# A change to a kernel

A Trainium2 kernel in raw Bass. Each change is traced through the code before it is run; then its result is given, and at the end why.

## The inputs

The reference program's inputs, by name, type and shape:

~~~text
x: float32 [8, 512, 512]
ctx_1024: float32 [8, 512, 512]
g_xattn: float32 [1]
g_ffn: float32 [1]
L0_xattn_Wq: float32 [512, 512]
L0_xattn_bq: float32 [512]
L0_xattn_Wk: float32 [512, 512]
L0_xattn_bk: float32 [512]
L0_xattn_Wv: float32 [512, 512]
L0_xattn_bv: float32 [512]
L0_xattn_Wo: float32 [512, 512]
L0_xattn_bo: float32 [512]
L0_xattn_w1: float32 [64, 3]
L0_xattn_b1: float32 [64]
L0_xattn_w2: float32 [64, 64]
L0_xattn_b2: float32 [64]
L0_xattn_w3: float32 [1, 64]
L0_xattn_b3: float32 [1]
L0_ffn_w1: float32 [2048, 512]
L0_ffn_w2: float32 [512, 2048]
~~~

## The kernel

This version passes the check below. Parts that the changes do not touch are left out, as marked.

~~~python
import math
from contextlib import ExitStack
import concourse.bass as bass
from concourse import mybir
F32 = mybir.dt.float32
F16 = mybir.dt.float16
F8 = mybir.dt.float8e4
ALU = mybir.AluOpType
ACT = mybir.ActivationFunctionType
AX = mybir.AxisListType
P = 128
B, S, D = 8, 512, 512
H, DK = 16, 32
HID = 2048
DH = 64
T = S // P
C = D // P
KC = HID // P
NB = HID // S
G4 = P // DK
EPS = 1e-5
WSCALE = 64.0
QSCALE = 1.0 / math.sqrt(DK)
LOG_T_MIN, LOG_T_MAX = math.log(0.1), math.log(10.0)
SHIFT = 3 * DK
MAGIC = float(3 * 2 ** 22 + 0x6600)
# ... lines 27 to 43 stand in the diff
    def __add__(self, n):
        return Turn(self.step, self.first + n)
# ... lines 46 to 49 left out
class Waits:
# ... lines 51 to 59 left out
        if value.step not in self.fresh:
# ... lines 61 to 66 left out
    def stand(self):
        if self.turn is not None and self.fresh:
            self.eng.sem_inc(self.stood, 1)
# ... lines 70 to 79 stand in the diff
            uses += some(f"turn{t}", 2)
# ... lines 81 to 98 left out
def mm_use(i, stage, k=0):
    if isinstance(i, int) and not 1 <= i <= 6:
        n = STARTS[i] + USES[i][stage, k]
        return n % MM, n // MM
    n = STARTS[1] + USES[1][stage, k]
    return n % MM, (i - 1) * (USES_ALL // MM) + n // MM
def nth(b, per, k):
    return (b + 1) * per + k
class Chain:
    def __init__(self, waits, sem, per, b):
        self.waits, self.sem, self.per, self.base, self.n = waits, sem, per, nth(b, per, 0), 0
# ... lines 110 to 129 left out
def flamingo_kernel(nc, x, ctxT, g_xattn, g_ffn, WqT, bq, WkT, bk, WvT, bv, WoT, bo,
                    w1T, b1, w2T, b2, w3T, b3, f1T, f2T, out):
    with ExitStack() as ctx:
        def sb(name, shape, dt=F32):
            return ctx.enter_context(nc.sbuf_tensor(name, shape, dt))
        def sem(name):
            return ctx.enter_context(nc.semaphore(name))
        qst = [sb(f"qst{p}", [P, H, S], F16) for p in range(2)]
        kst = [sb(f"kst{p}", [P, H, S], F16) for p in range(2)]
        vbuf = [sb(f"vbuf{p}", [P, T, D]) for p in range(2)]
        w_hi = {n: sb(f"w{n}_hi", [P, C, D], F16) for n in "kvqo"}
        w_lo = {n: sb(f"w{n}_lo", [P, C, D], F16) for n in "kvqo"}
        f1 = sb("f1", [P, C, HID], F8)
        f2 = sb("f2", [P, KC, D], F8)
        region1 = sb("region1", [P, 2, T * S])
# ... lines 145 to 149 left out
        region2 = sb("region2", [P, 6, S])
# ... lines 151 to 162 left out
        xT = region4[:, :].bitcast(F16).rearrange("p (l c n) -> p l c n", l=2, c=C)
# ... lines 164 to 167 left out
        c_hi = sb("c_hi", [P, C, S], F16)
        c_lo = sb("c_lo", [P, C, S], F16)
        xres = sb("xres", [P, T, D])
# ... lines 171 to 178 stand in the diff
        ones16 = sb("ones16", [P, P], F16)
# ... lines 180 to 182 left out
        bqk = sb("bqk", [P, 2, C])
# ... lines 184 to 190 left out
        gates = sb("gates", [P, 2])
        tg = sb("tg", [P, 2])
# ... lines 193 to 196 left out
        whalf = sb("whalf", [P, 2, 2])
# ... lines 198 to 201 left out
        zwide = sb("zwide", [P, S // DK])
# ... lines 203 to 208 stand in the diff
        hid1 = sb("hid1", [DH, H])
# ... lines 210 to 228 left out
        mm_ps = b_ps + [o_ps, z_ps]
        mm_16 = [m[:, :].bitcast(F16).rearrange("p (c n) -> p c n", n=P) for m in mm_ps]
        small_in, bqk_in, ident_in = sem("small_in"), sem("bqk_in"), sem("ident_in")
# ... lines 232 to 238 stand in the diff
        qst_in, kst_in, mrow_in = sem("qst_in"), sem("kst_in"), sem("mrow_in")
# ... lines 240 to 246 stand in the diff
        per = {}
# ... lines 248 to 277 left out
        x_lo_done = per_batch("x_lo_done", T)
        c_half = per_batch("c_half", C)
        c_done = per_batch("c_done", C)
        qk_done = per_batch("qk_done", 2 * C)
        qk_lo_done = per_batch("qk_lo_done", 2 * C)
# ... lines 283 to 288 left out
        hq_done = per_batch("hq_done", T)
# ... lines 290 to 296 stand in the diff
            return range(first, first + dense[point])
        def set_tiles(i, s):
# ... lines 299 to 305 stand in the diff
            sp_waits = Waits(sp, stood)
            def at(b):
                return b if isinstance(b, int) else sp_waits.turn * b.step + b.first
            def load_x(b, n):
                if n < 2:
                    sp_waits.wait_ge(c_done, nth(b, C, C - 1 + n))
                else:
                    sp_waits.wait_ge(x_lo_done, nth(b, T, n - 1))
                t = X_ORDER[n]
                sp.dma_start(cin[:, n % 2, :], x[at(b), t * P:(t + 1) * P, :]).then_inc(x_in[n % 2], 16)
            def load_c(b, c):
                if c >= 2:
                    sp_waits.wait_ge(c_done, nth(b, C, c - 1))
                elif not (isinstance(b, int) and b == 1):
                    sp_waits.wait_ge(x_lo_done, nth(b - 1, T, 3 + c))
                else:
                    sp_waits.wait_ge(c_done, nth(0, C, c + 1))
                sp.dma_start(cin[:, c % 2, :], ctxT[at(b), c * P:(c + 1) * P, :]) \
                    .then_inc(c_in[c % 2], 16)
            def load_res(b):
                sp_waits.wait_ge(out_done, (b + 1) * 16 * T)
                sp.dma_start(xres[:, :, :], x[at(b)].rearrange("(t p) d -> p t d", p=P)).then_inc(res_in, 16)
# ... lines 328 to 365 stand in the diff
                    sp_waits.wait_ge(mm_free[bank_n], before + 1)
# ... lines 367 to 374 left out
            def load_w(n, wT):
                sp.dma_start(w_from[n].rearrange("p (c n) -> p c n", c=C),
                             wT.rearrange("(c p) n -> p c n", p=P)).then_inc(w_in[n], 16)
# ... lines 378 to 381 left out
            sp.dma_start(xin[:, :, :], x[0].rearrange("(t p) d -> p t d", p=P)).then_inc(x_first, 16)
# ... lines 383 to 393 stand in the diff
                sp.dma_start(b12[:, 0:1], b1.rearrange("(p o) -> p o", o=1)).then_inc(small_in, 16)
                sp.dma_start(b12[:, 1:2], b2.rearrange("(p o) -> p o", o=1)).then_inc(small_in, 16)
            for f in range(3):
                sp.dma_start(w1r[:, f, :], w1T[f].partition_broadcast(P)).then_inc(small_in, 16)
# ... lines 398 to 406 stand in the diff
        SMALL_LOADS = 10 * 16
        @block.gpsimd
        def _(pool):
            pool_waits = Waits(pool, stood)
# ... lines 411 to 423 left out
                               base=0, pattern=[[-1, P]], channel_multiplier=1).then_inc(ident_in, 1)
# ... lines 425 to 432 stand in the diff
                pool_waits.wait_ge(bias_in, 32)
                pool.tensor_scalar(bias_hi, bias_row, WSCALE, None, ALU.mult).then_inc(bias_step, 1)
# ... lines 435 to 442 left out
            def split_c(b, c):
                pool_waits.wait_ge(c_in[c % 2], b * (16 * C // 2) + 16 * (c // 2 + 1) - 16 * C // 2)
                pool_waits.stand()
# ... lines 446 to 451 stand in the diff
                pool_waits.wait_ge(y_scaled, nth(b, C, G + 1))
                pool_waits.stand()
                pool.tensor_copy(yT[:, 0, G, :], y32).then_inc(y_hi, 1)
                pool_waits.wait_ge(y_hi, nth(b, C, G + 1))
                pool.tensor_tensor(yT[:, 1, G, :], y32, yT[:, 0, G, :], ALU.subtract).then_inc(y_done, 1)
# ... lines 457 to 471 left out
            def split_x(b, n, source):
                half = x_split[X_ORDER[n]]
                pool_waits.wait_ge(x_norm, nth(b, T, n + 1))
                pool_waits.stand()
                pool.tensor_copy(half[:, 0, :], source(n)).then_inc(x_hi_done, 1)
                pool_waits.wait_ge(x_hi_done, nth(b, T, n + 1))
                pool.tensor_tensor(half[:, 1, :], source(n), half[:, 0, :], ALU.subtract).then_inc(x_lo_done, 1)
            def from_cin(n):
# ... lines 480 to 506 stand in the diff
                    pool_waits.wait_ge(mm_free[bank_n], before + 1)
# ... lines 508 to 531 stand in the diff
                    inverse_deviation(i - 1, mv2, mv2_done, var2_eps, rstd2, rstd2_done)
# ... lines 533 to 538 stand in the diff
            act_waits = Waits(act, stood)
            def weight_hi(n, name):
                act_waits.wait_ge(w_in[name], 16)
# ... lines 542 to 557 stand in the diff
                n, t = k // T, k % T
                act_waits.wait_ge(a_max, nth(b, H * T, k + 1))
# ... lines 560 to 577 left out
            def body(i, par):
                has_a, has_b, has_p = stages(i)
                for s in range(SETS):
                    for g in range(G4):
                        if has_b:
                            second_exp(i - 1, s, g)
                        if has_a and g - 1 in set_tiles(i, s):
# ... lines 585 to 592 stand in the diff
                def qk_out(n, stage):
                    kq = 1 if n < C else 0
                    bank_n, before = mm_use(i, stage, n % C)
# ... lines 596 to 603 stand in the diff
                        .then_inc(qk_done, 1)
# ... lines 605 to 608 left out
                for n in range(C):
                    tiles_a(n)
                    if has_p:
# ... lines 612 to 638 stand in the diff
                        qk_out(C + n, "Q")
                    for t in range(1, T, 2) if has_b and n == 1 else ():
                        bank_n, before = mm_use(i, "xq", t)
# ... lines 642 to 647 stand in the diff
                    nc.scalar.activation(hid[:, :], mm_ps[bank_n][0:DH, 0:H], ACT.Gelu,
                                         bias=b12[:, n:n + 1]).then_inc(mm_free[bank_n], 1)
# ... lines 650 to 689 left out
        def _(dve):
# ... lines 691 to 701 left out
            def weight_lo(n, name):
                dve_waits.wait_ge(w_hi_done, n + 1)
                vec.scalar_tensor_tensor(out=w_lo[name][:, :, :].rearrange("p c n -> p (c n)"),
                                         in0=w_from[name], scalar=WSCALE,
                                         in1=w_hi[name][:, :, :].rearrange("p c n -> p (c n)"),
                                         op0=ALU.mult, op1=ALU.subtract).then_inc(w_lo_done, 1)
# ... lines 708 to 859 left out
            def result(i, t):
                bank_n, before = mm_use(i, f"down{t}")
                dve_waits.wait_ge(mm_full[bank_n], before + 1)
# ... lines 863 to 872 stand in the diff
                dve_waits.wait_ge(mm_free[bank_n], before + 1)
                if k == 0:
                    vec.tensor_scalar(s1_127[:, :], wmean[:, 0:1], 1.0 / 127.0, None, ALU.mult)
                else:
# ... lines 877 to 899 stand in the diff
            dve_waits.wait_ge(setup_tanh, 1)
            vec.tensor_scalar(tg_w[:, :], tg[:, 0:1], 1.0 / WSCALE, None, ALU.mult).then_inc(setup_dve, 1)
# ... lines 902 to 924 stand in the diff
                for n in range(C):
# ... lines 926 to 933 stand in the diff
                    tiles_a(C + t)
# ... lines 935 to 938 left out
                if has_b:
                    c.link(residual_stat(i, T - 1))
                    dve_waits.stand()
# ... lines 942 to 952 stand in the diff
                        norm_residual(i - 1, c)
                    if has_b and t == 1:
                        quantise_x(i - 1, c)
                for n in range(C):
                    tiles_a(C + 2 * T + n)
                    if has_b and n == 1:
# ... lines 959 to 964 stand in the diff
# ... lines 965 to 984 left out
        def _(pe):
            pe_waits = Waits(pe, stood)
            mat = nc.tensor.matmul
            def take(i, stage, k=0):
                bank_n, before = mm_use(i, stage, k)
                if not (isinstance(before, int) and before == 0):
                    pe_waits.wait_ge(mm_free[bank_n], before)
                return bank_n
            def drained(i, stage, k=0):
                bank_n, before = mm_use(i, stage, k)
                pe_waits.wait_ge(mm_free[bank_n], before + 1)
            def split_product(bank_n, left, right, tiles=(), bias=None):
                tiles = list(tiles)
# ... lines 998 to 1006 stand in the diff
                    ins = mat(mm_ps[bank_n][:, :], ones16[:, :], bias16[:, bias, :], start=False, stop=True)
                ins.then_inc(mm_full[bank_n], 1)
            def rested(i, has_p, banks):
# ... lines 1010 to 1018 stand in the diff
                slot, t = slot_of(k // T), k % T
                pe_waits.wait_ge(a_exp, nth(b, H * T, k + 1 - A_BANKS))
                mat(a_ps[k % A_BANKS][:, :], qst[par][0:SHIFT, slot, t * P:(t + 1) * P], kst[par][0:SHIFT, slot, :],
                    start=True, stop=True).then_inc(a_full, 1)
# ... lines 1023 to 1040 left out
            def denominators(b, s):
# ... lines 1042 to 1046 left out
                              start=k == 0, stop=k == T - 1)
# ... lines 1048 to 1053 stand in the diff
                if has_b:
                    pe_waits.wait_ge(mrow_in, i * 16)
                    rested(i, has_p, b_ps)
                for s in range(SETS):
# ... lines 1058 to 1072 stand in the diff
                def tiles_a(point):
                    return [lambda k=k: score_a(i, par, k) for k in dense_tiles(i, point)] if has_a else []
# ... lines 1075 to 1081 stand in the diff
                        pe_waits.wait_ge(w_lo_done, 1)
                c_parts = [lambda c, n, x=x: x[:, c, n] for x in (c_hi, c_lo)]
# ... lines 1084 to 1095 left out
                for t in range(T):
                    if has_b:
                        split_product(take(i, "W", t),
                                      [lambda c, l=l: yT[:, l, c, t * P:(t + 1) * P] for l in range(2)],
# ... lines 1100 to 1106 stand in the diff
                        for l in range(2):
                            for c in range(C):
# ... lines 1109 to 1130 stand in the diff
                        split_product(take(i, "Q", n), [lambda c, w=w: w["q"][:, c, cols] for w in (w_hi, w_lo)],
                                      [lambda c, l=l: xT[:, l, c, :] for l in range(2)], tiles_a(C + 2 * T + n))
# ... lines 1133 to 1139 stand in the diff
                            bank_n = take(i, "xq", t)
# ... lines 1141 to 1163 left out
                def down(t):
# ... lines 1165 to 1170 left out
                    ins.then_inc(mm_full[bank_n], 1)
# ... lines 1172 to 1177 stand in the diff
                    if has_b:
# ... lines 1179 to 1182 left out
                            up(t + 2)
# ... lines 1184 to 1190 stand in the diff
                        nc.tensor.transpose(mm_ps[bank_n][0:H * T, 0:P], nmax[:, :, :].rearrange("p h t -> p (h t)"),
# ... lines 1192 to 1239 left out
~~~

## The check

Each version is built for the chip and then run in the instruction-level simulator with its race detector on. The run must end, and the outputs must be finite and agree with the reference within bounds. A version can fail by a data race, a semaphore race, a deadlock, NaN or inf, wrong values, a read of memory that it has not written, or a refusal by the build. The simulator fills memory that was never written with NaN and refuses most reads of bytes that still belong to an earlier tile.

## Change 1, to the kernel above

~~~diff
--- before.py
+++ after.py
@@ -27,17 +27,22 @@
 OFFSET = 1536.0
 SETS = C * T
 A_PLAN = (40, (2, 2, 2, 2, 1, 1, 1, 1, 1, 1, 1, 1, 2, 2, 2, 2))
+A_PLAN_0 = (28, (3, 3, 3, 3, 0, 0, 0, 0, 3, 3, 3, 3, 3, 3, 3, 3))
+A_HEAD = 4
 A_PLAN_7 = (48, (2, 2, 2, 2, 2, 2, 2, 2, 0, 0, 0, 0, 0, 0, 0, 0))
 X_ORDER = (2, 3, 0, 1)
 X_STATS_AT = (8, 13)
 NORM_AT = ((0, 3), (1, 0), (1, 2))
 A_BANKS, E_SLOTS, E_LATE, S_LATE = 4, 3, 1, 2
-assert all(sets + sum(dense) == H * T for sets, dense in (A_PLAN, A_PLAN_7))
+assert all(sets + sum(dense) == H * T for sets, dense in (A_PLAN_0, A_PLAN, A_PLAN_7))
 LINKS_NORM, LINKS_W, LINKS_M, LINKS_F = 3 * C, 6, 11, 5 * T
 LOWEST = -3.0e38
 BIAS_STEPS = 6
-F_STEPS = 6
-SETUP_STEPS = G4 + 7
+SETUP_STEPS = G4 + 6
+MAGNITUDES_AT = {0: 2, 1: 3, 2: 6, 3: 4, 5: 5, 6: 7}
+SCALES_AT = {4: 0, 9: 1}
+TERNARY_AT = {11: 6, 13: 4, 15: 5}
+POOL_CHUNKS, DVE_CHUNKS = (0, 1, 2, 3, 7), (6, 4, 5)
 class Turn:
     def __init__(self, step, first):
         self.step, self.first = step, first
@@ -70,10 +75,13 @@
 def bank_uses(setup, has_p, has_b, has_a):
     def some(stage, count, present=True):
         return [(stage, k) for k in range(count)] if present else []
-    uses = some("S", 1, setup == 0) + some("K", C, has_p) + some("W", T, has_b)
-    uses += some("X", T, has_p) + some("V", T, has_p)
+    uses = some("S", 2, setup == 0) + some("K", C, has_p) + some("W", T, has_b)
+    if setup == 0:
+        uses += some("V", T, has_p) + some("X", T, has_p)
+    else:
+        uses += some("X", T, has_p) + some("V", T, has_p and setup is None)
     uses += some("Q", C, has_p)[:2] + some("xq", T, has_b) + some("Q", C, has_p)[2:]
-    uses += some("S", 1, setup == -1)
+    uses += some("V", T, has_p and setup == -1)
     uses += some("up0", NB, has_b) + some("up1", NB, has_b)
     for t in range(T):
         if has_b:
@@ -171,8 +179,10 @@
         spare = [a[:, :, :].bitcast(F32).rearrange("p (s h) n -> p s (h n)", s=2) for a in (qst[1], kst[1])]
         w_from = {"k": vbuf[1][:, :, :].rearrange("p t n -> p (t n)"),
                   "v": xres[:, :, :].rearrange("p t n -> p (t n)"), "q": spare[0][:, 0, :], "o": spare[0][:, 1, :]}
-        f_from = [spare[1][:, 0, :], spare[1][:, 1, :]] + [w_from[n] for n in "kvqokv"]
-        f_abs_out = region1[:, 0, :]
+        f_again = w_from["v"]
+        f_from = [spare[1][:, 0, :], spare[1][:, 1, :], f_again, region1[:, 1, :], w_from["q"], w_from["o"],
+                  w_from["k"], region2[:, 0:4, :].rearrange("p s n -> p (s n)")]
+        f_abs_out = f2[:, :, :].rearrange("p k n -> p (k n)").bitcast(F32)
         ident16 = sb("ident16", [P, P], F16)
         ident32 = sb("ident32", [P, P])
         ones32 = sb("ones32", [P, P])
@@ -203,6 +213,7 @@
         nmax = sb("nmax", [P, H, T])
         stat = sb("stat", [P, H * T, 6])
         mstep = sb("mstep", [P, 4, H * T])
+        above = [mstep[:, :, :].rearrange("p k n -> p (k n)").bitcast(F16), region2[:, 0, :].bitcast(F16)[:, 0:S]]
         qksum = [sb(f"qksum{p}", [P, 2 * C]) for p in range(2)]
         qkprod = sb("qkprod", [P, C])
         feat = sb("feat", [P, 3, H])
@@ -232,7 +243,7 @@
         w_in = {n: sem(f"w{n}_in") for n in "kvqo"}
         c_in = [sem(f"c_in{n}") for n in range(2)]
         c_first = [sem(f"c_first{n}") for n in range(C)]
-        f_in = [sem(f"f_in{n}") for n in range(8)]
+        f_in = [sem(f"f_in{n}") for n in range(9)]
         kst_ones = sem("kst_ones")
         x_first, res_in = sem("x_first"), sem("res_in")
         x_in = [sem(f"x_in{n}") for n in range(2)]
@@ -240,7 +251,9 @@
         out_done = sem("out_done")
         stood = sem("stood")
         setup_dve, setup_tanh, w_hi_done, w_lo_done = sem("setup_dve"), sem("setup_tanh"), sem("w_hi_done"), sem("w_lo_done")
-        f_abs, f_sum, f_tern = sem("f_abs"), sem("f_sum"), sem("f_tern")
+        f_abs, f_sum, f_below = sem("f_abs"), sem("f_sum"), sem("f_below")
+        tern_step, tern_pool, tern_dve = sem("tern_step"), sem("tern_pool"), sem("tern_dve")
+        bq_scaled = sem("bq_scaled")
         bias_in, bias_step = sem("bias_in"), sem("bias_step")
         mm_full = [sem(f"mm_full{n}") for n in range(MM)]
         mm_free = [sem(f"mm_free{n}") for n in range(MM)]
@@ -290,7 +303,7 @@
         def slot_of(n):
             return (n % G4) * C + n // G4
         def a_plan(i):
-            return A_PLAN_7 if isinstance(i, int) and i == 7 else A_PLAN
+            return {0: A_PLAN_0, 7: A_PLAN_7}[i] if isinstance(i, int) else A_PLAN
         def dense_tiles(i, point):
             sets, dense = a_plan(i)
             first = sets + sum(dense[:point])
@@ -299,7 +312,7 @@
             sets = a_plan(i)[0]
             first = sets * s // SETS
             count = sets * (s + 1) // SETS - first
-            return {g: first + n for n, g in enumerate({2: (0, 2), 3: (0, 1, 2)}[count])}
+            return {g: first + n for n, g in enumerate({1: (1,), 2: (0, 2), 3: (0, 1, 2)}[count])}
         block = ctx.enter_context(nc.Block())
         @block.sync
         def _(sp):
@@ -328,38 +341,64 @@
             def stack(b, par):
                 for stage, dst, s_in, first in ((stage_k, kst[par], kst_in, 0), (stage_q, qst[par], qst_in, C)):
                     if isinstance(b, int) and b == 1 and first == C:
-                        sp_waits.wait_ge(f_tern, 8)
+                        load_f(8)
+                        sp_waits.wait_ge(tern_dve, 3)
+                    if isinstance(b, int) and b == 1 and first == 0:
+                        sp_waits.wait_ge(tern_pool, 2)
+                    if isinstance(b, int) and b <= 1 and first == 0:
+                        sp_waits.wait_ge(bias_step, 1)
+                        sp.dma_start(kst[par][SHIFT:SHIFT + 1, :, :].rearrange("o h n -> o (h n)"),
+                                     ones16[0:H * T, :]).then_inc(kst_ones, 16)
                     sp_waits.wait_ge(qk_lo_done, nth(b, 2 * C, first + C))
                     for slot, part in enumerate((0, 0, 1) if first == 0 else (0, 1, 0)):
                         for g in range(G4):
                             sp.dma_start(dst[slot * DK:(slot + 1) * DK, g * C:(g + 1) * C, :],
                                          stage[g * DK:(g + 1) * DK, part, :, :]).then_inc(s_in, 16)
             def load_f(n):
+                if n == 2:
+                    sp_waits.wait_ge(w_lo_done, 3)
+                elif n == 3:
+                    sp_waits.wait_ge(x_lo_done, nth(0, T, T))
+                elif n == 4:
+                    sp_waits.wait_ge(w_lo_done, 2)
+                elif n == 5:
+                    sp_waits.wait_ge(w_lo_done, 4)
+                elif n == 6:
+                    sp_waits.wait_ge(w_lo_done, 1)
+                elif n == 7:
+                    sp_waits.wait_ge(kst_in, 16 * 3 * G4)
+                elif n == 8:
+                    sp_waits.wait_ge(tern_pool, 3)
+                dst = f_again if n == 8 else f_from[n]
+                n_f2 = min(n, 7) - 4
                 if n < 4:
-                    sp.dma_start(f_from[n], f1T[n * P:(n + 1) * P, :]).then_inc(f_in[n], 16)
+                    sp.dma_start(dst, f1T[n * P:(n + 1) * P, :]).then_inc(f_in[n], 16)
                 else:
-                    sp.dma_start(f_from[n].rearrange("p (k n) -> p k n", k=4),
-                                 f2T.rearrange("(k p) n -> p k n", p=P)[:, 4 * (n - 4):4 * (n - 3), :]) \
+                    sp.dma_start(dst.rearrange("p (k n) -> p k n", k=4),
+                                 f2T.rearrange("(k p) n -> p k n", p=P)[:, 4 * n_f2:4 * (n_f2 + 1), :]) \
                         .then_inc(f_in[n], 16)
             def body(i, par):
                 has_a, has_b, has_p = stages(i)
+                first = isinstance(i, int) and i == -1
                 if isinstance(i, int) and i == 0:
-                    sp_waits.wait_ge(w_lo_done, 4)
-                    load_f(5)
-                    for n in (6, 7):
-                        sp_waits.wait_ge(f_tern, n - 3)
+                    load_f(2)
+                    load_f(3)
+                    load_c(1, 0)
+                    load_c(1, 1)
+                    for n in (4, 5, 7):
                         load_f(n)
-                if has_b:
+                    load_c(1, 2)
+                    load_c(1, 3)
+                elif has_p and not first:
+                    for c in range(C):
+                        load_c(i + 1, c)
+                if has_p and not first:
+                    for n in range(T):
+                        load_x(i + 1, n)
+                if has_b:
+                    sp_waits.wait_ge(tern_pool, 5)
                     load_res(i - 1)
-                if has_p and not (isinstance(i, int) and i == -1):
-                    for c in range(2):
-                        load_c(i + 1, c)
                 if has_p:
-                    for c in range(2, C) if not (isinstance(i, int) and i == -1) else ():
-                        load_c(i + 1, c)
-                    if not (isinstance(i, int) and i == -1):
-                        for n in range(T):
-                            load_x(i + 1, n)
                     stack(i + 1, 1 - par)
                 if has_a:
                     bank_n, before = mm_use(i, "M", 0)
@@ -383,11 +422,11 @@
             with nc.allow_non_contiguous_dma(reason="a few small vectors, once"):
                 sp.dma_start(bqk[:, 0, :], bq.rearrange("(g p) -> p g", p=P)).then_inc(bqk_in, 16)
                 sp.dma_start(bqk[:, 1, :], bk.rearrange("(g p) -> p g", p=P)).then_inc(bqk_in, 16)
-            load_w("v", WvT)
             load_w("q", WqT)
-            load_w("o", WoT)
             sp.dma_start(bias_row[:, 0, :], bv.partition_broadcast(P)).then_inc(bias_in, 16)
             sp.dma_start(bias_row[:, 1, :], bo.partition_broadcast(P)).then_inc(bias_in, 16)
+            load_w("v", WvT)
+            load_w("o", WoT)
             sp.dma_start(gates[:, 0:1], g_xattn.partition_broadcast(P)).then_inc(small_in, 16)
             sp.dma_start(gates[:, 1:2], g_ffn.partition_broadcast(P)).then_inc(small_in, 16)
             with nc.allow_non_contiguous_dma(reason="a few small vectors, once"):
@@ -398,9 +437,7 @@
             sp.dma_start(w2s[:, :], w2T[:, :]).then_inc(small_in, 16)
             sp.dma_start(w3c[:, :], w3T[:, :]).then_inc(small_in, 16)
             sp.dma_start(b3s[:, :], b3.partition_broadcast(P)).then_inc(small_in, 16)
-            for n in range(5):
-                if n >= 2:
-                    sp_waits.wait_ge(w_lo_done, n - 1)
+            for n in (0, 1, 6):
                 load_f(n)
             iterations(sp, sp_waits, body)
             sp_waits.wait_ge(out_done, (B + 1) * 16 * T)
@@ -425,8 +462,6 @@
             pool.affine_select(out=ident32[:, :], in_=ident32[:, :], compare_op=ALU.not_equal, fill=1.0,
                                base=0, pattern=[[-1, P]], channel_multiplier=1).then_inc(ident_in, 1)
             pool_waits.wait_ge(ident_in, 7)
-            pool.memset(kst[0][SHIFT:SHIFT + 1, :, :], 1.0).then_inc(kst_ones, 1)
-            pool_waits.wait_ge(kst_ones, 1)
             pool.memset(ones16[:, :], 1.0).then_inc(bias_step, 1)
             pool.memset(bias16[:, :, :], 0.0).then_inc(bias_step, 1)
             def biases():
@@ -446,6 +481,28 @@
                 pool.tensor_copy(c_hi[:, c, :], cin[:, c % 2, :]).then_inc(c_half, 1)
                 pool_waits.wait_ge(c_half, nth(b, C, c + 1))
                 pool.tensor_tensor(c_lo[:, c, :], cin[:, c % 2, :], c_hi[:, c, :], ALU.subtract).then_inc(c_done, 1)
+            def make_ternary(n):
+                k, again = n // 4, n == 7
+                w = f_again if again else f_from[n]
+                dst = f1[:, n, :] if n < 4 else f2[:, 4 * (n - 4):4 * (n - 3), :].rearrange("p k n -> p (k n)")
+                high = above[1 if again else 0]
+                pool_waits.wait_ge(f_sum, 2 * k + 2)
+                if again:
+                    pool_waits.wait_ge(f_in[8], 16)
+                    pool_waits.wait_ge(kst_in, 2 * 16 * 3 * G4)
+                for m in range(4):
+                    part = slice(m * S, (m + 1) * S)
+                    step = 3 * (4 * POOL_CHUNKS.index(n) + m)
+                    if step > 0:
+                        pool_waits.wait_ge(tern_step, step)
+                    pool.tensor_scalar(high, w[:, part], whalf[:, 1, k:k + 1], None, ALU.is_gt).then_inc(tern_step, 1)
+                    pool_waits.wait_ge(tern_step, step + 1)
+                    pool.tensor_scalar(w[:, part], w[:, part], whalf[:, 0, k:k + 1], None, ALU.is_lt) \
+                        .then_inc(tern_step, 1)
+                    pool_waits.wait_ge(tern_step, step + 2)
+                    pool.tensor_tensor(dst[:, part], high, w[:, part], ALU.subtract, saturate=False).then_inc(tern_step, 1)
+                pool_waits.wait_ge(tern_step, step + 3)
+                pool.sem_inc(tern_pool, 1)
             def split_y(b, G):
                 pool_waits.wait_ge(zrow_done, nth(b, C, G + 1))
                 pool.tensor_tensor(y32, y32, zrow, ALU.mult).then_inc(y_scaled, 1)
@@ -480,27 +537,7 @@
                 return cin[:, n % 2, :]
             def body(i, par):
                 has_a, has_b, has_p = stages(i)
-                if isinstance(i, int) and i == 0:
-                    pool_waits.wait_ge(setup_dve, SETUP_STEPS)
-                    pool_waits.wait_ge(f_tern, 2)
-                    pool_waits.wait_ge(qk_lo_done, nth(0, 2 * C, 2 * C))
-                    pool.memset(kst[1][SHIFT:SHIFT + 1, :, :], 1.0).then_inc(kst_ones, 1)
-                    pool_waits.wait_ge(kst_ones, 2)
-                first = isinstance(i, int) and i == -1
-                if has_p and not first:
-                    for c in range(C):
-                        split_c(i + 1, c)
-                if has_b:
-                    split_y(i - 1, 0)
-                if has_p and not first:
-                    normalise_x(i + 1, 0, from_cin)
-                    for n in range(2):
-                        split_x(i + 1, n, from_cin)
-                if has_b:
-                    split_y(i - 1, 1)
-                    split_y(i - 1, 2)
-                if has_p and not first:
-                    normalise_x(i + 1, 1, from_cin)
+                first, second = (isinstance(i, int) and i == n for n in (-1, 0))
                 def split_qk(n):
                     bank_n, before = mm_use(i, "K" if n < C else "Q", n % C)
                     pool_waits.wait_ge(qk_done, nth(i + 1, 2 * C, n + 1))
@@ -508,24 +545,51 @@
                     stage = stage_k if n < C else stage_q
                     pool.tensor_tensor(stage[:, 1, n % C, :], qk32[:, n % 2, :], stage[:, 0, n % C, :],
                                        ALU.subtract).then_inc(qk_lo_done, 1)
+                if second:
+                    bank_n, before = mm_use(-1, "V", T - 1)
+                    pool_waits.wait_ge(mm_full[bank_n], before + 1)
+                if has_p and not first:
+                    for c in range(C):
+                        split_c(i + 1, c)
+                        if second and c % 2 == 1:
+                            make_ternary(c // 2)
+                if has_b:
+                    split_y(i - 1, 0)
+                if has_p and not first and not second:
+                    normalise_x(i + 1, 0, from_cin)
+                    for n in range(2):
+                        split_x(i + 1, n, from_cin)
+                if has_b:
+                    split_y(i - 1, 1)
+                    split_y(i - 1, 2)
+                if has_p and not first and not second:
+                    normalise_x(i + 1, 1, from_cin)
                 if first:
                     inverse_deviation(0, mv1, mv1_done, var1_eps, rstd1, rstd1_done, parts=2, part=1, inc=2)
+                    split_qk(0)
+                    split_qk(1)
                     for n in range(T):
                         half = x_split[X_ORDER[n]]
                         pool_waits.wait_ge(x_norm, nth(0, T, n + 1))
                         pool_waits.wait_ge(x_hi_done, nth(0, T, n + 1))
                         pool.tensor_tensor(half[:, 1, :], xin[:, X_ORDER[n], :], half[:, 0, :], ALU.subtract) \
                             .then_inc(x_lo_done, 1)
+                    biases()
                 for n in range(C):
-                    if has_p:
+                    if has_p and not (first and n < 2):
                         split_qk(n)
+                    if second and n % 2 == 1:
+                        normalise_x(1, n // 2, from_cin)
+                        split_x(1, n - 1, from_cin)
+                        split_x(1, n, from_cin)
                     if has_b and n == 1:
                         split_y(i - 1, C - 1)
-                if first:
-                    biases()
+                if second:
+                    make_ternary(2)
+                    make_ternary(3)
                 if has_b and has_p:
                     pool_waits.wait_ge(y_done, nth(i - 1, C, C))
-                if has_p and not first:
+                if has_p and not first and not second:
                     for n in range(2, T):
                         split_x(i + 1, n, from_cin)
                 if has_b:
@@ -533,6 +597,8 @@
                 if has_p:
                     for n in range(C, 2 * C):
                         split_qk(n)
+                if second:
+                    make_ternary(7)
             iterations(pool, pool_waits, body)
         @block.scalar
         def _(act):
@@ -542,16 +608,11 @@
                 nc.scalar.activation(w_hi[name][:, :, :].rearrange("p c n -> p (c n)"), w_from[name],
                                      ACT.Copy, scale=WSCALE).then_inc(w_hi_done, 1)
             weight_hi(0, "k")
-            weight_hi(1, "v")
-            weight_hi(2, "q")
-            act_waits.wait_ge(small_in, SMALL_LOADS)
-            nc.scalar.activation(tg[:, :], gates[:, :], ACT.Tanh).then_inc(setup_tanh, 1)
+            weight_hi(1, "q")
             def magnitudes(n):
                 act_waits.wait_ge(f_in[n], 16)
                 if n > 0:
-                    act_waits.wait_ge(f_abs, n)
-                if n == 4:
-                    act_waits.wait_ge(qst_in, 16 * 3 * G4)
+                    act_waits.wait_ge(f_abs, (0, 1, 2, 3, 6, 4, 5, 7).index(n))
                 nc.scalar.activation(f_abs_out, f_from[n], ACT.Abs,
                                      accum_out=wabs[:, n // 4, n % 4:n % 4 + 1]).then_inc(f_abs, 1)
             def first_exp(b, k):
@@ -585,8 +646,8 @@
                             late_exp(i, set_tiles(i, s)[g - 1])
                     if has_a and G4 - 1 in set_tiles(i, s):
                         late_exp(i, set_tiles(i, s)[G4 - 1])
-                    if isinstance(i, int) and i == 0 and s < 4:
-                        magnitudes(4 + s)
+                    if isinstance(i, int) and i == 0 and s in MAGNITUDES_AT:
+                        magnitudes(MAGNITUDES_AT[s])
                 def tiles_a(point):
                     for k in dense_tiles(i, point) if has_a else ():
                         late_exp(i, k)
@@ -596,8 +657,6 @@
                     act_waits.wait_ge(mm_full[bank_n], before + 1)
                     if n >= 2:
                         act_waits.wait_ge(qk_lo_done, nth(i + 1, 2 * C, n - 1))
-                    if n == C and isinstance(i, int) and i <= 0:
-                        act_waits.wait_ge(f_abs, 4 * (i + 2))
                     bias, scale = bqk[:, kq, n % C:n % C + 1], (1.0 if kq else QSCALE) / WSCALE
                     nc.scalar.activation(qk32[:, n % 2, :], mm_ps[bank_n][:, :], ACT.Identity, bias=bias, scale=scale,
                                          accum_out=qksum[1 - par][:, kq * C + n % C:kq * C + n % C + 1]) \
@@ -612,27 +671,34 @@
                         qk_out(n, "K")
                 for t in range(T):
                     tiles_a(C + t)
-                for n in range(T) if has_p else ():
-                    bank_n, before = mm_use(i, "X", n)
-                    t = X_ORDER[n]
-                    act_waits.wait_ge(mm_full[bank_n], before + 1)
-                    nc.scalar.activation(xT[:, :, :, t * P:(t + 1) * P].rearrange("p l c n -> p (l c) n"),
-                                         mm_16[bank_n], ACT.Copy).then_inc(mm_free[bank_n], 1)
-                if isinstance(i, int) and i == 0:
-                    act_waits.wait_ge(f_tern, 7)
-                for t in range(T):
-                    tiles_a(C + T + t)
-                    if has_p:
-                        bank_n, before = mm_use(i, "V", t)
+                def x_out():
+                    for n in range(T):
+                        bank_n, before = mm_use(i, "X", n)
+                        t = X_ORDER[n]
                         act_waits.wait_ge(mm_full[bank_n], before + 1)
-                        nc.scalar.activation(vbuf[1 - par][:, t, :], mm_ps[bank_n][:, :], ACT.Copy,
-                                             scale=1.0 / WSCALE).then_inc(mm_free[bank_n], 1)
-                if isinstance(i, int) and i == -1:
+                        nc.scalar.activation(xT[:, :, :, t * P:(t + 1) * P].rearrange("p l c n -> p (l c) n"),
+                                             mm_16[bank_n], ACT.Copy).then_inc(mm_free[bank_n], 1)
+                def v_out():
+                    for t in range(T):
+                        tiles_a(C + T + t)
+                        if has_p:
+                            bank_n, before = mm_use(i, "V", t)
+                            act_waits.wait_ge(mm_full[bank_n], before + 1)
+                            nc.scalar.activation(vbuf[1 - par][:, t, :], mm_ps[bank_n][:, :], ACT.Copy,
+                                                 scale=1.0 / WSCALE).then_inc(mm_free[bank_n], 1)
+                first, second = (isinstance(i, int) and i == n for n in (-1, 0))
+                if has_p and not second:
+                    x_out()
+                if first:
+                    weight_hi(2, "v")
                     weight_hi(3, "o")
-                    for n in range(4):
-                        magnitudes(n)
-                if isinstance(i, int) and i == -1:
-                    act_waits.wait_ge(setup_dve, SETUP_STEPS)
+                    act_waits.wait_ge(bq_scaled, 1)
+                else:
+                    if second:
+                        act_waits.wait_ge(tern_dve, 1)
+                    v_out()
+                if second:
+                    x_out()
                 for n in range(C):
                     tiles_a(C + 2 * T + n)
                     if has_p:
@@ -642,6 +708,12 @@
                         act_waits.wait_ge(mm_full[bank_n], before + 1)
                         nc.scalar.activation(xqT[:, :, t * P:(t + 1) * P], mm_16[bank_n][:, 0:C, :], ACT.Copy,
                                              bias=-OFFSET).then_inc(mm_free[bank_n], 1)
+                if first:
+                    magnitudes(0)
+                    magnitudes(1)
+                    v_out()
+                    act_waits.wait_ge(small_in, SMALL_LOADS)
+                    nc.scalar.activation(tg[:, :], gates[:, :], ACT.Tanh).then_inc(setup_tanh, 1)
                 def mlp(n, hid):
                     bank_n, before = mm_use(i, "M", n + 1)
                     act_waits.wait_ge(mm_full[bank_n], before + 1)
@@ -863,10 +935,10 @@
                 vec.scalar_tensor_tensor(out=xres[:, t, :], in0=mm_ps[bank_n][:, :], scalar=out_scale[:, t:t + 1],
                                          in1=xres[:, t, :], op0=ALU.mult, op1=ALU.add) \
                     .then_inc(mm_free[bank_n], 1)
-            def ternary_scale(i, k):
+            def ternary_scale(k):
                 dve_waits.wait_ge(f_abs, 4 * (k + 1))
                 vec.tensor_reduce(wsum[:, k:k + 1], wabs[:, k, :], AX.X, ALU.add).then_inc(f_sum, 1)
-                bank_n, before = mm_use(i, "S", 0)
+                bank_n, before = mm_use(0, "S", k)
                 dve_waits.wait_ge(mm_full[bank_n], before + 1)
                 vec.tensor_scalar(wmean[:, k:k + 1], mm_ps[bank_n][:, 0:1], 1.0 / (HID * D), EPS,
                                   ALU.mult, ALU.max).then_inc(mm_free[bank_n], 1)
@@ -877,23 +949,24 @@
                     vec.tensor_scalar(s2_127[:, :], wmean[:, 1:2], tg[:, 1:2], None, ALU.mult)
                 vec.tensor_scalar(whalf[:, 0, k:k + 1], wmean[:, k:k + 1], -0.5, None, ALU.mult)
                 vec.tensor_scalar(whalf[:, 1, k:k + 1], wmean[:, k:k + 1], 0.5, None, ALU.mult).then_inc(f_sum, 1)
-                dve_waits.wait_ge(f_sum, F_STEPS * k + 2)
             def make_ternary(n):
-                w, k = f_from[n], n // 4
-                dst = f1[:, n, :] if n < 4 else f2[:, 4 * (n - 4):4 * (n - 3), :].rearrange("p k n -> p (k n)")
-                vec.tensor_scalar(dst, w, whalf[:, 0, k:k + 1], None, ALU.is_lt, saturate=False) \
-                    .then_inc(f_sum, 1)
-                dve_waits.wait_ge(f_sum, F_STEPS * k + 3 + n % 4)
-                vec.scalar_tensor_tensor(out=dst, in0=w, scalar=whalf[:, 1, k:k + 1], in1=dst,
-                                         op0=ALU.is_gt, op1=ALU.subtract, saturate=False).then_inc(f_tern, 1)
+                order = DVE_CHUNKS.index(n)
+                w = f_from[n]
+                dst = f2[:, 4 * (n - 4):4 * (n - 3), :].rearrange("p k n -> p (k n)")
+                dve_waits.wait_ge(f_sum, 4)
+                vec.tensor_scalar(dst, w, whalf[:, 0, 1:2], None, ALU.is_lt, saturate=False).then_inc(f_below, 1)
+                dve_waits.wait_ge(f_below, order + 1)
+                vec.scalar_tensor_tensor(out=dst, in0=w, scalar=whalf[:, 1, 1:2], in1=dst,
+                                         op0=ALU.is_gt, op1=ALU.subtract, saturate=False).then_inc(tern_dve, 1)
             weight_lo(0, "k")
             stat_first_x()
-            weight_lo(1, "v")
+            weight_lo(1, "q")
             norm_first_x()
-            weight_lo(2, "q")
             dve_waits.wait_ge(bqk_in, 32)
+            vec.tensor_scalar(bqk[:, 0, :], bqk[:, 0, :], QSCALE, None, ALU.mult).then_inc(bq_scaled, 1)
+            weight_lo(2, "v")
+            weight_lo(3, "o")
             dve_waits.wait_ge(small_in, SMALL_LOADS)
-            vec.tensor_scalar(bqk[:, 0, :], bqk[:, 0, :], QSCALE, None, ALU.mult).then_inc(setup_dve, 1)
             for f, factor in enumerate((1.0 / (S * S), -1.0 / S, 1.0 / (S * (S - 1.0) * (S / 2) ** 2))):
                 vec.tensor_scalar(w1r[:, f, :], w1r[:, f, :], factor, None, ALU.mult).then_inc(setup_dve, 1)
             vec.tensor_scalar(w3s[:, :], ones32[0:DH, :], w3c[:, 0:1], None, ALU.mult).then_inc(setup_dve, 1)
@@ -902,23 +975,22 @@
             vec.tensor_scalar(tg[:, 1:2], tg[:, 1:2], 1.0 / 127.0, None, ALU.mult).then_inc(setup_dve, 1)
             def body(i, par):
                 has_a, has_b, has_p = stages(i)
+                second = isinstance(i, int) and i == 0
                 for s in range(SETS):
                     for g in range(G4):
                         if has_a and g in set_tiles(i, s):
                             tile_a(i, set_tiles(i, s)[g])
                         if has_b and (s % T, g) in NORM_AT and s >= T:
                             normalise(i - 1, s // T - 1, NORM_AT.index((s % T, g)))
-                    if has_p and not (isinstance(i, int) and i == -1) and s in X_STATS_AT:
+                    if has_p and has_b and s in X_STATS_AT:
                         stat_x(i + 1, X_STATS_AT.index(s))
-                    if isinstance(i, int) and i == 0:
-                        if s == 6:
-                            ternary_scale(0, 1)
-                        if s in (9, 12):
-                            make_ternary(s // 3 + 1)
+                    if second and s in SCALES_AT:
+                        ternary_scale(SCALES_AT[s])
+                    if second and s in TERNARY_AT:
+                        make_ternary(TERNARY_AT[s])
                 def tiles_a(point):
                     for k in dense_tiles(i, point) if has_a else ():
                         tile_a(i, k)
-                first = isinstance(i, int) and i == -1
                 if has_b:
                     normalise(i - 1, C - 1, 0)
                     normalise(i - 1, C - 1, 1)
@@ -926,8 +998,8 @@
                     tiles_a(n)
                     if has_b and n == 0:
                         normalise(i - 1, C - 1, 2)
-                    if isinstance(i, int) and i == 0 and n in (1, 3):
-                        make_ternary(6 + n // 2)
+                    if second and n % 2 == 0:
+                        stat_x(1, n // 2)
                 if has_b:
                     c = Chain(dve_waits, w_link, LINKS_W, i - 1)
                 for t in range(T):
@@ -942,11 +1014,6 @@
                     for t in range(T):
                         ins = vec.bn_aggr(mv2[:, t, :], st6[:, t, :])
                     ins.then_inc(mv2_done, 1)
-                if first:
-                    weight_lo(3, "o")
-                    ternary_scale(-1, 0)
-                    for n in range(4):
-                        make_ternary(n)
                 for t in range(T):
                     tiles_a(C + T + t)
                     if has_b and t == 0:
@@ -959,6 +1026,8 @@
                         turned_xq(i)
                 for late in range(H * T - S_LATE, H * T) if has_a else ():
                     row_stat(i, late)
+                if second:
+                    dve_waits.wait_ge(tern_pool, 4)
                 if has_a:
                     features(i, par)
                 if has_b:
@@ -998,9 +1067,10 @@
                 if tiles:
                     tiles.pop(0)()
                 pairs = [(c, l, r) for c in range(C) for l, r in ((0, 0), (0, 1), (1, 0))]
-                for c, l, r in pairs:
-                    if tiles and (c, l, r) == pairs[len(pairs) // 2]:
-                        tiles.pop(0)()
+                places = {len(pairs) * (n + 1) // (len(tiles) + 1): tile for n, tile in enumerate(tiles)}
+                for n, (c, l, r) in enumerate(pairs):
+                    if n in places:
+                        places[n]()
                     ins = mat(mm_ps[bank_n][:, :], left[l](c), right[r](c),
                               start=(c, l, r) == pairs[0], stop=bias is None and (c, l, r) == pairs[-1])
                 if bias is not None:
@@ -1010,9 +1080,9 @@
                 for k in range(MM):
                     if mm_ps[mm_use(i, "K" if has_p else "W", k)[0]] in banks:
                         take(i, "K" if has_p else "W", k)
-            def magnitude_sum(i, k):
-                pe_waits.wait_ge(f_sum, F_STEPS * k + 1)
-                bank_n = take(i, "S", 0)
+            def magnitude_sum(k):
+                pe_waits.wait_ge(f_sum, 2 * k + 1)
+                bank_n = take(0, "S", k)
                 mat(mm_ps[bank_n][:, 0:1], ones32[:, :], wsum[:, k:k + 1], start=True, stop=True) \
                     .then_inc(mm_full[bank_n], 1)
             def score_a(b, par, k):
@@ -1048,6 +1118,7 @@
                 ins.then_inc(set_used, 1)
             def body(i, par):
                 has_a, has_b, has_p = stages(i)
+                first, second = (isinstance(i, int) and i == n for n in (-1, 0))
                 if has_a:
                     pe_waits.wait_ge(qst_in, (i + 1) * (16 * 3 * G4))
                     pe_waits.wait_ge(kst_in, (i + 1) * (16 * 3 * G4))
@@ -1058,15 +1129,15 @@
                     for g in range(G4):
                         if has_b:
                             score_b(i - 1, 1 - par, s, g)
-                        if has_a and g in set_tiles(i, s):
+                        if has_a and g in set_tiles(i, s) and not (second and set_tiles(i, s)[g] < A_HEAD):
                             score_a(i, par, set_tiles(i, s)[g])
                         if has_b:
                             if s > 0 and g == 1:
                                 values(i, has_p, i - 1, 1 - par, s - 1)
                             if s > 0 and g == 3:
                                 denominators(i - 1, s - 1)
-                    if isinstance(i, int) and i == 0 and s == 6:
-                        magnitude_sum(0, 1)
+                    if second and s in SCALES_AT:
+                        magnitude_sum(SCALES_AT[s])
                 if has_b:
                     values(i, has_p, i - 1, 1 - par, SETS - 1)
                     denominators(i - 1, SETS - 1)
@@ -1075,7 +1146,6 @@
                 def alone(tiles):
                     for tile in tiles:
                         tile()
-                first = isinstance(i, int) and i == -1
                 if has_p:
                     pe_waits.wait_ge(c_done, nth(i + 1, C, C))
                     if first:
@@ -1100,7 +1170,7 @@
                                       [lambda c, w=w: w["o"][:, c, :] for w in (w_hi, w_lo)], tiles_a(C + t), bias=1)
                     else:
                         alone(tiles_a(C + t))
-                if has_p:
+                def turned_x():
                     for n, t in enumerate(X_ORDER):
                         pe_waits.wait_ge(x_lo_done, nth(i + 1, T, n + 1))
                         bank_n = take(i, "X", n)
@@ -1109,22 +1179,34 @@
                                 ins = nc.tensor.transpose(mm_16[bank_n][:, l * C + c, :],
                                                           x_split[t][:, l, c * P:(c + 1) * P], ident16[:, :])
                         ins.then_inc(mm_full[bank_n], 1)
+                def v_products():
+                    for t in range(T):
+                        rows = slice(t * P, (t + 1) * P)
+                        if first and t >= 2:
+                            if t == 2:
+                                pe_waits.wait_ge(qst_in, 16 * 3 * G4)
+                                pe_waits.wait_ge(kst_in, 16 * 3 * G4)
+                            score_a(0, 0, 2 * t - 4)
+                            score_a(0, 0, 2 * t - 3)
+                        if has_p:
+                            split_product(take(i, "V", t), [lambda c, x=x: x(c, rows) for x in c_parts],
+                                          [lambda c, w=w: w["v"][:, c, :] for w in (w_hi, w_lo)], tiles_a(C + T + t),
+                                          bias=0)
+                        else:
+                            alone(tiles_a(C + T + t))
+                if has_p and not second:
+                    turned_x()
                 if first:
                     pe_waits.wait_ge(w_lo_done, 2)
-                    pe_waits.wait_ge(bias_step, BIAS_STEPS)
-                for t in range(T):
-                    rows = slice(t * P, (t + 1) * P)
-                    if has_p:
-                        split_product(take(i, "V", t), [lambda c, x=x: x(c, rows) for x in c_parts],
-                                      [lambda c, w=w: w["v"][:, c, :] for w in (w_hi, w_lo)], tiles_a(C + T + t), bias=0)
-                    else:
-                        alone(tiles_a(C + T + t))
+                else:
+                    v_products()
+                if second:
+                    turned_x()
                 if has_p:
                     for t in range(T):
                         drained(i, "X", t)
-                        drained(i, "V", t)
-                    if first:
-                        pe_waits.wait_ge(w_lo_done, 3)
+                        if not first:
+                            drained(i, "V", t)
                 for n in range(C):
                     cols = slice(n * P, (n + 1) * P)
                     if has_p:
@@ -1133,7 +1215,9 @@
                     else:
                         alone(tiles_a(C + 2 * T + n))
                     if first and n == C - 1:
-                        magnitude_sum(-1, 0)
+                        pe_waits.wait_ge(w_lo_done, 3)
+                        pe_waits.wait_ge(bias_step, BIAS_STEPS)
+                        v_products()
                     if has_b and n == 1:
                         for t in range(T):
                             pe_waits.wait_ge(xq_done, nth(i - 1, T, t + 1))
@@ -1172,6 +1256,8 @@
                 if has_b:
                     for t in range(T):
                         drained(i, "xq", t)
+                    pe_waits.wait_ge(tern_pool, 5)
+                    pe_waits.wait_ge(tern_dve, 3)
                     up(0)
                     up(1)
                 for t in range(T):
@@ -1184,7 +1270,7 @@
                     if has_a and t == 0:
                         if isinstance(i, int) and i == 0:
                             pe_waits.wait_ge(setup_dve, SETUP_STEPS)
-                            pe_waits.wait_ge(kst_ones, 2)
+                            pe_waits.wait_ge(kst_ones, 32)
                         pe_waits.wait_ge(feat_done, nth(i, 1, 1))
                         bank_n = take(i, "M", 0)
                         pe_waits.stand()
~~~

### Trace

1. The hunks in diff order.
 - Constants: A_PLAN_0, A_HEAD, F_STEPS dropped, SETUP_STEPS from G4+7 to G4+6, schedule tables for the ternary work.
 - bank_uses: "S" becomes two uses at setup 0; V and X swap at setup 0; V moves behind Q at setup -1.
 - Buffers: f_from, f_again, f_abs_out (now in f2), `above` (mstep and region2[:,0]).
 - Semaphores: f_in grows to 9; f_below, tern_step, tern_pool, tern_dve, bq_scaled are new; f_tern goes.
 - SP: kst ones row by DMA, load_f waits, load order.
 - Pool: make_ternary, reordered body.
 - Act: magnitudes order, x_out, v_out.
 - DVE: ternary_scale, make_ternary, stat_x placement.
 - PE: places, magnitude_sum, head scores, V order, waits before up.

2. Counts of the plan. A_PLAN_0: 28 + (12+0+12+12)=64=H*T. The sets: 28*s//16 gives counts 1 or 2 (28/16=1.75), covered by {1,2,3}. A_PLAN: 40+8+4... = 40+(8+4+4+8)=64. With A_HEAD 4, PE issues k=0..3 in iteration -1 within v_products at t=2,3: 2t-4=0,1 and 2,3. In iteration 0 sets with k<4 are skipped. `a_exp` wait for k<4 is nth(0,64,k+1-4)=64+k-3, at most 64 at k=3. nth(0,...) has base 64, so that value must be there before the first tile; Waits or a per-batch preset deals with it, as for the old k=0..3, where the same wait ran at iteration 0. A possible initial add of per lies in lines left out (per_batch).

3. Parity for the head: score_a(0,0,k) uses qst[0], kst[0]. Body -1 stacks b=0 into 1-par; with par=1 at -1 that is 0. The wait qst_in≥192 and kst_in≥192 precedes; the row at SHIFT lies outside 0:SHIFT. Closed.

4. Could PE deadlock at iteration -1? V at t=2 waits for stacked q, which needs qk_lo_done up to 8 at batch 0: Pool split_qk(4..7), Act qk_out for Q n, PE Q. Q precedes V in PE now. Act: K, x_out, weight_hi v, weight_hi o, bq_scaled, Q, magnitudes 0 and 1, v_out. magnitudes(0) waits f_in[0] (spare[1][0] in kst[1], loaded with no wait). SP order: load_f 0,1,6, then body, stack(0,0). load_f(6) waits w_lo_done 1 (k, done by DVE first). stack k waits bias_step≥1, from the ones16 memset early. Closed.

5. Pool in -1: split_qk(0), (1), then x_lo, biases, split_qk 2,3, then Q. PE X waits x_lo_done; PE K products come first and split_qk(2) sits behind the x split. K product 2 needs a bank; Act qk_out(2) waits qk_lo_done n-1=1, fine; qk_out(3) waits 2. x_norm comes from DVE norm_first_x, after weight_lo(1,"q"), after w_hi_done 2 from Act. Act weight_hi(1,"q") is ahead of the body. No cycle. biases waits bias_in 32, a load issued. split_x in -1 waits x_hi_done; unchanged.

6. Weight ordering. w_lo_done: k=1, q=2, v=3, o=4. PE: K waits 1; Q waits 2; V waits 3. load_f(4), into w_from["q"], waits 2; load_f(5), "o", waits 4; load_f(6), "k", waits 1; load_f(2), "v", waits 3. All correct: each waits on the weight_lo that reads last after w_hi. DVE's weight_lo(3,"o") waits w_hi_done 4: Act's weight_hi(3) comes before bq_scaled wait; DVE does bq_scaled before weight_lo v. Closed.

7. Does f_from[2]=xres's bytes ("v") survive? Chunk 2 sits there, then chunk 7 again (f_again) after tern_pool≥3. Pool order (0,1,2,3,7): tern_pool 3 means 0,1,2 done. load_res waits tern_pool≥5. Does any other work at i=0 touch xres? result is for has_b only. Closed.

8. Chunk 6 in vbuf[1]: Act v_out at i=0 writes vbuf[1-par]=vbuf[1], waits tern_dve≥1. DVE_CHUNKS (6,4,5), chunk 6 first, at s=11. Closed. Chunks 4, 5 in qst[1]: stack(1) q waits tern_dve 3. Chunks 0, 1 in kst[1]: stack k waits tern_pool 2. But the ones row DMA for kst[1] follows that wait. Closed.

9. Chunk 3 in region1[:,1]: load waits x_lo_done nth(0,4,4)=8, i.e. batch 0 all split. Region1 seems to hold xin and its aliases (lines left out). Chunk 3 is read by Pool after split_qk(3); then x_split for batch 1 also sits somewhere in lines left out: split_x(1,...) runs before make_ternary(2),(3). Whether region1[:,1] is used at i=0 by e-slots or transposes cannot be told. xin is [P,T,D] F32, 8 KiB, matching region1[:,0] or [:,1]; the old f_abs_out used region1[:,0]. Not decided.

10. Chunk 7 first in region2[:,0:4]: load waits kst_in≥192, stage_k/ stage_q likely there. Pool at i=0 writes stage k through split_qk, and Act's magnitudes(7) reads region2. kst_in is for batch 0's k staging only; if region2[:,0:4] were stage_q too, qst_in would be needed. PE waits qst_in 192 before its head and before i=0's sets. Stages hold [P,2,C,S] F16 = 8 KiB, four slots of S F32: stage_k is 0:4 by size; 6 slots would leave 4 KiB for others, so stage_q cannot fit there as well. Act's magnitudes(7) at s=6, and later stage_k writes by Act/Pool (split_qk at i=0): Pool's hi write or Act's follows. The stage hi write by which engine stands in a line left out; Act's qk_out K waits mm_full of PE's K, which PE issues after its wait for f_sum 3, raised by DVE behind f_abs 8, so it is ordered after Act's magnitudes(7), and qk_done then follows. Pool waits on qk_done. Closed.

11. Pool `above[1]`=region2[:,0] for chunk 7 again: waits kst_in≥384, i.e. batch 1 K staged. stage_k is next written in i=1. Pool itself writes stage_k in split_qk; Act's qk_out K at i=1 waits mm_full of PE's K, and PE waits there for c_done of batch 2, which Pool raises after make_ternary(7). mstep as above[0]: 4*64 F32 = 1 KiB = 512 F16 = S. DVE features writes mstep after tern_pool 4. But chunk 7 uses above[1]. Closed.

12. f_abs_out in f2: bytes KC*D=8192 F8=2048 F32, shape matches. Act's Abs writes f2 for all eight chunks; DVE's and Pool's f2 writes wait f_sum 4, after f_abs 8. Order list: f_abs index for n: (0,1,2,3,6,4,5,7): waits 2→2, 3→3, 6→4, 4→5, 5→6, 7→7. MAGNITUDES_AT: s0:2, s1:3, s2:6, s3:4, s5:5, s6:7. Right order. ternary_scale(0) needs 4: s=4; but f_abs 4 needs {0,1,2,3}. Good. scale(1) at s=9.

13. Pool at i=0: first waits V T-1 full, then split_c 0,1, make_ternary(0) waits f_sum 2, split_c 2,3, make_ternary(1). SP: load_f2, load_f3, load_c(1,0),(1,1), 4, 5, 7, c2, c3. load_c(1,2) waits c_done of c=1. Pool needs f_sum 2, which needs load_f2 and 3. No cycle: load_f(7) waits kst_in. load_c(1,0) at b=1 waits c_done nth(0,C,1)=5, so cin is free; c_first feeds batch 0.

14. Who replaces bias with the gate values? SETUP_STEPS = G4+6=10: count in DVE: previously G4+7 included the bqk increment, now moved to bq_scaled. Act's Q formerly waited setup_dve; now bq_scaled. tg on Act follows v_out at -1; DVE waits setup_tanh before the body; scale needs tg. s1_127 etc. unchanged. DVE in -1 has norm work before? norm_first_x runs earlier. PE V does not need DVE. Closed.

15. f_sum counts: each ternary_scale adds 2: 1,2,3,4. PE waits 2k+1. The wait after `.then_inc(f_sum,1)` of whalf disappears from DVE, but make_ternary waits 4. DVE's wmean → tensor_scalar read waits mm_free, printed. s1_127 wait unchanged.

16. Bank order at setup 0: S,S,K,(W none),V,X,Q. PE: S, K, v_products, turned_x, Q. Act: K, v_out, x_out, Q. At -1: K, X, Q(2), Q(2), V. USES bookkeeping for 1..6 untouched; total counts shift by the S use, and STARTS computed from uses. USES_ALL//MM requires steady total divisible by MM: unchanged. mm_use in loop i uses STARTS[1]+USES[1], then n%MM; `(i-1)*(USES_ALL//MM)`: fine. STARTS[1] count moved: setup S 1+1 earlier, 2+0 now; same.

17. Does x_out at i=0 after v_out hold up Pool? X needs x_lo_done for batch 1, from Pool's split_x inside the split_qk loop at n=1 and 3. normalise_x(1,0) needs DVE stat_x(1,0) at n=0. stat_x reads x_in loaded by load_x n<2, waiting c_done nth(1,C,3+n): n=1 gives nth(1,4,4)=12 reachable after split_c. load_x(2) waits x_lo_done nth(1,4,1), after split_x. stat_x(1,1) runs on DVE at n=2, between dense tiles tiles_a(2),(3), with PE score_a in K n=2,3. PE K 2 → Act qk_out(2) waits qk_lo_done n-1=1 past batch. Pool split_qk(1), normalise_x(0), split. DVE stat_x(1,1) waits x_in for n=2,3: needs split_x(0),(1), needs normalise_x(1,0), needs split_qk(0),(1), already available from K 0,1. PE proceeds with dense tiles; tiles at K 2,3 wait only on a banks behind DVE stat; no loop back to Pool except through K 0,1. K n=1's own dense tile is before DVE stat. K 1 contains dense tiles k+..., which need a_exp, and Act's late_exp needs DVE tile_a, with stat_x(1,0) between n=0 and n=1: waits x_in 0,1, which wait on c_done, which waits on make_ternary(0) (Pool), f_sum 2 from s=4. make_ternary(1) does not gate c_done beyond c=3. Closed.

18. SP: load_x(2),(3) come before stack(1), load_x needs only Pool splits, and these precede stack. Pool's make_ternary(2) needs tern count; stack k waits tern_pool 2. Stack q calls load_f(8): waits tern_pool 3. Pool make_ternary(2),(3) then split_qk(4..7), then make_ternary(7) waiting f_in[8] and kst_in 384. SP after load_f(8) waits tern_dve 3, then qk_lo_done; f_in[8] is issued. DVE: tern_pool 4 before features. No cycle. Body 1: load_c(2), load_x(2), then load_res. Pool is free then. At i=1 SP load_c(2,0) waits x_lo_done nth(1,4,3), fine.

19. The ones row: DMA of ones16[0:H*T,:]: 64 partitions × 128 = 8192 F16 against kst row 1×16×512=8192. Shapes differ: destination "o (h n)" is [1,8192], source [64,128]. Element counts match; the other DMAs in `stack` have matched shapes ([32,4,512] with [32,4,512]). The Trainium skill does not say that shapes must match; the ordering of elements is irrelevant, all being 1.0. kst_ones 16 then 32 matches the PE wait 32. The ones memset is ordered by bias_step≥1: two memsets raise bias_step, ones16 first and then bias16, on Pool without a wait. The wait for 1 could be met by either only if Pool completes out of order; Pool is FIFO in the skill's account, one engine's increments.

20. Operand legality: Pool tensor_scalar with pointer scalar from whalf, F16 and F32 outputs, SBUF only; dst F8 subtract of 0/1 values with saturate False. In-place is_lt on w after high read w: ordered by tern_step waits. Steps: index(7)=4, 3*(16+m). Order of the first step 0 skips. sem_inc(tern_pool) after waiting step+3: sound. Cross-core partition rule: same partitions.

21. PE reads f1 in up and f2 in down at i=1: waits tern_pool 5 and tern_dve 3, printed before up(0). wabs accumulations read by tensor_reduce after f_abs.

22. Forecast: each new access traced meets a wait, with chunk 3 in region1 the least visible; its loading gate `x_lo_done, nth(0, T, T)` and tern_pool 4 before features are what hold it. The riskiest printed access is chunk 7 over xres, closed by `load_f(8)` waiting tern_pool 3 and load_res waiting tern_pool 5. A pass is the likelier forecast, with a race in the unseen region aliases as the remaining risk.

Verdict before the run: it passes the check (chance of passing: 66 in 100).

### Result

The version passed the check.

## Why change 1 passed

A near version failed with a data race:

~~~text
RaceCondition: Single-core race (core 0)
WRITE(c_hi) without proper synchronization with prior op READ(c_hi) which is PE instruction #130, but this WRITE is only synchronized with PE instructions through #128.
Prior Instruction I-6195 :  PE Matmult out=[dt.float32@o_ps_set:[[512, 128], [1, 512]]] in=[dt.float16@wv_lo_set:[[2048, 128], [1, 512]], dt.float16@c_hi_set:[[2048, 128], [1, 128]]] start_tensor_calc=False stop_tensor_calc=False tile_size=(128, 128) tile_position=(0, 0) 
Current Instruction I-526 :  PL TensorCopy wait:S[c_in0]>=16 out=[dt.float16@c_hi_set:[[2048, 128], [1, 512]]] in=[dt.float32@cin_set:[[1024, 128], [1, 512]]]  update:S[c_half]++1
~~~

From that version to this one:

~~~diff
--- before.py
+++ after.py
@@ -546,4 +546,7 @@
                     pool.tensor_tensor(stage[:, 1, n % C, :], qk32[:, n % 2, :], stage[:, 0, n % C, :],
                                        ALU.subtract).then_inc(qk_lo_done, 1)
+                if second:
+                    bank_n, before = mm_use(-1, "V", T - 1)
+                    pool_waits.wait_ge(mm_full[bank_n], before + 1)
                 if has_p and not first:
                     for c in range(C):
~~~

The easiest place to break is `c_hi`, which batch 0's value products read and Pool rewrites for batch 1. The change moves those products in the first body: `bank_uses` puts "V" last at `setup == -1`, and PE calls `v_products()` only after the last Q product. Pool's last waits on PE there come through `split_qk`, whose `qk_done` covers products up to Q. While V stood before Q, that also covered V, because the skill page on TensorE says matmuls complete in program order. With V last it does not.

Without the added wait, Pool begins body 0 with `split_c(1, 0)`, whose own wait is `c_in[0]` at 32 + 16 - 32 = 16. That wait says that the new data has landed in `cin`, and nothing of the V products.

The near version's message shows exactly this: a PL TensorCopy into `c_hi` with `wait:S[c_in0]>=16` against a PE Matmult reading `wv_lo` and `c_hi`, instruction #130, with Pool synchronised only through #128.

The added lines take `mm_use(-1, "V", T - 1)` and wait for `mm_full[bank_n]` at `before + 1`. The last V group raises that semaphore at its final matmul, so all four groups have read `c_hi` and `c_lo` by then. The rule, that an overwrite must be ordered after the earlier read, comes from the message.

The trace in hindsight. Step 13 came nearest: "first waits V T-1 full" names the deciding wait, but no step mentions `c_hi` or says what the wait protects. Step 22 rests the pass on another place, chunk 7 over `xres`, so the real risk was not closed.

False steps:
- Step 13: "load_c(1,2) waits c_done of c=1". The wait is nth(1, 4, 1) = 9, one chunk of batch 1 done, which is c = 0, the previous user of `cin` slot 0.
- Step 14: "PE V does not need DVE". PE waits `w_lo_done` at 3 before `v_products()` in the first body, and DVE raises it in `weight_lo(2, "v")`, as step 6 had said. There is still no cycle, because DVE does that before it waits on `setup_tanh`.
- Step 22: "each new access traced meets a wait". Step 9 had ended "Not decided".

Steps 9, 10 and 11 rest on left-out lines for the aliases of `region1` and `region2`. The pass settles in the simulator that those aliases, and the [64,128] to [1,8192] ones DMA of step 19, raise no fault. None was run on a chip.

To carry over. When a change moves a group of matmuls later on TensorE, list the buffers the group reads and check whether their next writer on another engine was ordered only by a wait on work that used to follow the group.
